# A change to a kernel

A Trainium2 kernel in raw Bass. Each change is traced through the code before it is run; then its result is given, and at the end why.

## The inputs

From the reference program:

~~~python
kernel_name = 'mk_adaln_d1_jaxref_r8_1b7f66'
_drawn_inputs = setup_inputs
def setup_inputs(seed: int=0):
    np.random.seed(seed)
    _w = jnp.asarray
    def _L0_attn_setup():
        import jax, jax.numpy as jnp
        import numpy as np
        B, T, C = (2, 256, 128)
        DIM, H = (128, 16)
        HD = DIM // H
        key = jax.random.key(seed)
        ks = jax.random.split(key, 6)
        s_in = 1.0 / np.sqrt(C)
        s_proj = 1.0 / np.sqrt(DIM)
        return {'x': jax.random.normal(ks[0], (B, T, C), dtype=jnp.float32), 'Wqkv': jax.random.normal(ks[1], (C, 3 * DIM), dtype=jnp.float32) * s_in, 'bqkv': jnp.zeros((3 * DIM,), dtype=jnp.float32), 'r_sigma': jnp.float32(0.1), 'Wproj': jax.random.normal(ks[2], (DIM, C), dtype=jnp.float32) * s_proj, 'bproj': jnp.zeros((C,), dtype=jnp.float32)}
    _L0_attn_in = _L0_attn_setup()
    def _L0_ffn_setup():
        import jax, jax.numpy as jnp
        import numpy as np
        B, T, D_IN, D_OUT = (4, 256, 128, 128)
        N_EXPERTS, N_ACTIVE = (8, 2)
        key = jax.random.key(seed)
        k1, k2, k3, k4, k5 = jax.random.split(key, 5)
        s_in = 1.0 / np.sqrt(D_IN)
        x = jax.random.normal(k1, (B, T, D_IN), dtype=jnp.float32)
        w_router = jax.random.uniform(k2, (N_EXPERTS, D_IN), jnp.float32, -s_in, s_in)
        b_router = jax.random.uniform(k3, (N_EXPERTS,), jnp.float32, -s_in, s_in)
        w_experts = jax.random.uniform(k4, (N_EXPERTS, D_OUT, D_IN), jnp.float32, -s_in, s_in)
        b_experts = jax.random.uniform(k5, (N_EXPERTS, D_OUT), jnp.float32, -s_in, s_in)
        return {'x': x, 'w_router': w_router, 'b_router': b_router, 'w_experts': w_experts, 'b_experts': b_experts}
    _L0_ffn_in = _L0_ffn_setup()
    _L0_c = _w((lambda *s: np.random.randn(*s).astype(np.float32) * 0.05)(16, 128))
    _L0_wmod = _w((lambda *s: np.random.randn(*s).astype(np.float32) * 0.05)(128, 6 * 128) * 128 ** (-0.5))
    _d = {'L0_attn_x': _L0_attn_in['x'], 'L0_attn_Wqkv': _L0_attn_in['Wqkv'], 'L0_attn_bqkv': _L0_attn_in['bqkv'], 'L0_attn_r_sigma': _L0_attn_in['r_sigma'], 'L0_attn_Wproj': _L0_attn_in['Wproj'], 'L0_attn_bproj': _L0_attn_in['bproj'], 'L0_ffn_w_router': _L0_ffn_in['w_router'], 'L0_ffn_b_router': _L0_ffn_in['b_router'], 'L0_ffn_w_experts': _L0_ffn_in['w_experts'], 'L0_ffn_b_experts': _L0_ffn_in['b_experts'], 'L0_c': _L0_c, 'L0_wmod': _L0_wmod}
    _x0 = _d['L0_attn_x']
    _d['L0_attn_x'] = jax.random.normal(jax.random.fold_in(jax.random.key(seed), 1), (16, 256, 128), dtype=_x0.dtype)
    del _x0
    return _d
def setup_inputs(seed=0):
    import zlib
    import numpy as np
    out = dict(_drawn_inputs(seed))
    spreads = {'L0_attn_bqkv': (0.0, 0.1), 'L0_attn_bproj': (0.0, 0.614)}
    factors = {'L0_ffn_b_experts': 8.0}
    for name, (base, spread) in spreads.items():
        noise = np.random.default_rng([zlib.crc32(name.encode()), seed]).standard_normal(out[name].shape)
        drawn = base * np.exp(spread * noise) if base else spread * noise
        out[name] = jnp.asarray(drawn.astype(out[name].dtype))
    for name, factor in factors.items():
        out[name] = (out[name] * factor).astype(out[name].dtype)
    return out
~~~

## The kernel

This version passes the check below. Parts that the changes do not touch are left out, as marked.

~~~python
from contextlib import ExitStack
import concourse.bass as bass
from concourse import mybir
F32 = mybir.dt.float32
F32R = mybir.dt.float32r
U32 = mybir.dt.uint32
ALU = mybir.AluOpType
ACT = mybir.ActivationFunctionType
AX = mybir.AxisListType
LN_EPS = 1e-5
GATE_MIN = 0.25
def adaln_block(nc, x, w_qkv, b_qkv, sigma, w_proj, b_proj, w_router, b_router, w_experts, b_experts, cond, w_mod, out):
    NB, T, C = x.shape
    P = 128
    NT = T // P
    NE = w_router.shape[0]
    HD = 8
    H = C // HD
    R = 4
    G = H // R
    ROWS = P // R
    VH = 40
    NC = 4
    EC = NE // NC
    STEPS = NE * NT
    HE = NE // 2
    WIDE = NB - 3
    NQKV = 3 * C
    NN = 2 * R * 2 * G
    xv = x.rearrange("b (p t) c -> b p (t c)", t=NT)
    ov = out.rearrange("b (p t) c -> b p (t c)", t=NT)
    rb_dram = nc.dram_tensor("rb_rows", [NB, 3 * C], F32).ap()
    with ExitStack() as ctx:
        def sb(name, shape, dt=F32):
            return ctx.enter_context(nc.sbuf_tensor(name, shape, dt))
        def sem(name):
            return ctx.enter_context(nc.semaphore(name))
        scores = ctx.enter_context(nc.psum_tensor("scores", [P, R, NT * T], F32))
        att_ps = ctx.enter_context(nc.psum_tensor("att_ps", [P, 512], F32))
        ffn_ps = ctx.enter_context(nc.psum_tensor("ffn_ps", [P, 512], F32))
        mid_ps = ctx.enter_context(nc.psum_tensor("mid_ps", [P, 512], F32))
        qkv_ps = ctx.enter_context(nc.psum_tensor("qkv_ps", [P, 512], F32))
        x_all = sb("x_all", [P, NB, NT * C])
        rb_all = sb("rb_all", [P, NB, 3 * C])
# ... lines 45 to 47 left out
        wqk_sb = sb("wqk_sb", [P, 2, C])
# ... lines 49 to 68 left out
        scale_col = sb("scale_col", [P, 2, NB])
        shift_col = sb("shift_col", [P, 2, NB])
# ... lines 71 to 79 left out
        nw_pick = sb("nw_pick", [P, R, G])
        nw = sb("nw", [P, R, 2, G])
        stats = sb("stats", [P, 2, 2, 6])
# ... lines 83 to 89 stand in the diff
        norm_hi = sb("norm_hi", [P, T], F32R)
        norm_parts = sb("norm_parts", [P, T], F32R)
        st = sb("st", [P, 2, G, 2 * T], F32R)
        vpad = sb("vpad", [P, 2, NT, H, VH])
# ... lines 94 to 103 left out
        eq = sb("eq", [P, NT, 2, NE])
        mask = sb("mask", [P, 2, NT, 2, NE], F32R)
# ... lines 106 to 111 stand in the diff
        ld_gate = sem("ld_gate")
        ld_x = sem("ld_x")
        ld_x0 = sem("ld_x0")
        ld_x1 = sem("ld_x1")
        ld_xb = (sem("ld_xb0"), sem("ld_xb1"))
# ... lines 117 to 126 left out
        ld_rb = (sem("ld_rb0"), sem("ld_rb1"))
        st_in = (sem("st_in0"), sem("st_in1"))
        stored = sem("stored")
# ... lines 130 to 137 left out
        vpad1_ok = sem("vpad1_ok")
# ... lines 139 to 146 left out
        mod_sb = sem("mod_sb")
# ... lines 148 to 159 left out
        wet_sb = sem("wet_sb")
        wr_sb_ok = sem("wr_sb_ok")
        bn1 = sem("bn1")
        ve1 = sem("ve1")
        rstd1 = sem("rstd1")
        xn_ok = sem("xn_ok")
        xt_ps = sem("xt_ps")
        h1_ok = sem("h1_ok")
        qk_ps = sem("qk_ps")
        qkf_ok = sem("qkf_ok")
        hi_ok = sem("hi_ok")
        lo_ok = sem("lo_ok")
        sq_ok = sem("sq_ok")
        n_ps = sem("n_ps")
        nh_ok = sem("nh_ok")
        norm_ok = sem("norm_ok")
        v_ps = sem("v_ps")
        v_ok = sem("v_ok")
        qk_a = sem("qk_a")
        qk_b = sem("qk_b")
# ... lines 180 to 186 left out
        x1_ok = sem("x1_ok")
# ... lines 188 to 192 left out
        h2_ok = sem("h2_ok")
# ... lines 194 to 198 left out
        logit_ok = sem("logit_ok")
# ... lines 200 to 204 left out
        m_sb = sem("m_sb")
        b_ps = sem("b_ps")
# ... lines 207 to 212 stand in the diff
        res_ok = sem("res_ok")
        prod_ok = sem("prod_ok")
# ... lines 215 to 217 left out
        last_ok = sem("last_ok")
        def has(b):
# ... lines 220 to 226 stand in the diff
                return (qkv_ps[:, :], scores[:, 0, :], scores[:, 1, :], scores[:, 3, :])[c]
            return (ffn_ps[:, :], att_ps[:, :], qkv_ps[:, :], scores[:, 1, :])[c]
# ... lines 229 to 235 stand in the diff
            if b < WIDE:
                return mid_ps[:, T:T + NT * C]
            return mid_ps[:, 0:NT * C] if b < NB - 1 else scores[:, 2, 0:NT * C]
# ... lines 239 to 244 left out
        def steps(b, n):
            return STEPS * b + n - (STEPS // 2 if b == NB - 1 else 0)
        hl_f = hl[:, :, :].bitcast(F32)
# ... lines 248 to 251 left out
        def _(sp):
# ... lines 253 to 257 left out
            sp.dma_start(sig[:, 0:1], sigma.partition_broadcast(1)).then_inc(ld_sig, 16)
            sp.dma_start(we_sb[:, :, :], w_experts.rearrange("e o d -> o e d")).then_inc(ld_we, 16)
            sp.dma_start(wr_sb[:, :], w_router).then_inc(ld_wr, 16)
            sp.dma_start(bp16[:, :], b_proj.partition_broadcast(NB)).then_inc(ld_bp, 16)
            sp.dma_start(wproj_sb[:, :], w_proj).then_inc(ld_proj, 16)
            sp.dma_start(br_all[:, :], b_router.partition_broadcast(P)).then_inc(ld_br, 16)
            sp.dma_start(be_sb[0:NE, :], b_experts).then_inc(ld_be, 16)
            sp.dma_start(be_sb[NE:2 * NE, :], b_experts).then_inc(ld_be, 16)
            def stack(b):
                par = b % 2
# ... lines 268 to 273 stand in the diff
                sp.dma_start(st_f[1:P:4, par, :, :], hl_f[:, 0:4:3, :]).then_inc(done, 16)
                if b > 0:
                    sp.dma_start(st_f[2:P:4, par, :, :], hl_f[:, 1:3, :]).then_inc(done, 16)
                sp.wait_ge(norm_ok, b + 1)
                if b == 0:
                    sp.dma_start(st_f[11:P:16, par, :, T:2 * T], np_f[NN // 2:NN, :]).then_inc(done, 16)
                else:
                    for t in range(NT):
                        sp.dma_start(st_f[3:P:16, par, :, t * P:(t + 1) * P], np_f[2 * t * ROWS:(2 * t + 1) * ROWS, 0:P]).then_inc(done, 16)
# ... lines 283 to 307 stand in the diff
        def _(pool):
            nc.gpsimd.memset(ident[:, :], 0.0).then_inc(ident_z, 1)
# ... lines 310 to 318 left out
            def preset(par, half):
                nc.gpsimd.tensor_copy(st[:, par, :, half * T:(half + 1) * T],
                                      ones_col[:, half:half + 1].unsqueeze(1).broadcast_to([P, G, T])).then_inc(st_ok[par], 1)
            def rsqrt(n, b, par, bn, ve_ok, rstd_ok):
                pool.wait_ge(bn, b + 1)
                nc.gpsimd.tensor_tensor(ve[:, n, :], stats[:, n, par, 2:6:3], eps[:, :], ALU.add).then_inc(ve_ok, 1)
                pool.wait_ge(ve_ok, b + 1)
                nc.gpsimd.tensor_tensor(rstd[:, n, :], ve[:, n, :], expo[:, :], ALU.pow).then_inc(rstd_ok, 1)
            def normalise(b, par):
                pool.wait_ge(rstd1, b + 1)
                for t in range(NT):
                    i = nc.gpsimd.tensor_scalar(xn[:, par, t * C:(t + 1) * C], x_all[:, b, t * C:(t + 1) * C],
                                                stats[:, 0, par, 3 * t + 1:3 * t + 2], rstd[:, 0, t:t + 1], ALU.subtract, ALU.mult)
                i.then_inc(xn_ok, 1)
            def gate(b):
                par = b % 2
# ... lines 335 to 343 stand in the diff
                nc.gpsimd.tensor_tensor(x_all[:, b, :], x_all[:, b, :], gated[:, par, :], ALU.add).then_inc(res_ok, 1)
            def weigh(k):
                par = k % 2
                pool.wait_ge(ld_rb[par], 16 * (k // 2 + 1))
                if k == 0:
                    pool.wait_ge(ld_proj, 16)
                else:
                    pool.wait_ge(proj_ps, k)
# ... lines 352 to 385 stand in the diff
                q = (b - 1) % 2
                wide = gated[:, q, :].rearrange("p (t c) -> p t c", t=NT)
                for e in range(1, NE // 2):
# ... lines 389 to 391 left out
                    nc.gpsimd.tensor_tensor(wide, wide if e > 1 else prod[:, 0, :, :], prod[:, e, :, :], ALU.add).then_inc(sum_ok, 1)
                pool.wait_ge(acc_step, steps(b, 0))
                pool.wait_ge(sum_ok, NE // 2 - 1)
                nc.gpsimd.tensor_tensor(wide, wide, acc[:, q, 0, :, :], ALU.add).then_inc(sum_ok, 1)
# ... lines 396 to 404 left out
        def _(act):
# ... lines 406 to 411 left out
            def preset():
                act.wait_ge(cols_ok, 1)
                nc.scalar.copy(st[:, 0, :, T:2 * T], ones_col[:, 1:2].unsqueeze(1).broadcast_to([P, G, T])).then_inc(st_ok[0], 1)
# ... lines 415 to 420 left out
            def high_parts():
                act.wait_ge(qkf_ok, 1)
                nc.scalar.copy(hl[:, 0:4:2, :], qkf[:, :, :]).then_inc(hi_ok, 1)
            def norm_high(b):
                act.wait_ge(n_ps, b + 1)
                nc.scalar.copy(norm_hi[norm_tile(b)], qkv_ps[norm_tile(b)]).then_inc(nh_ok, 1)
# ... lines 427 to 433 left out
            def exp(k, g, half):
                n = G * k + g
                act.wait_ge((qk_a, qk_b)[half], n + 1)
                if k > 0:
                    act.wait_ge(pv_done, n - G + 1)
                nc.scalar.activation(probs[:, g, 2 * half:2 * half + 2, :], scores[:, 2 * half:2 * half + 2, :], ACT.Exp,
                                     scale=two_sigma).then_inc((exp_a, exp_b)[half], 1)
            def start_acc(b):
# ... lines 442 to 444 left out
                nc.scalar.copy(acc[:, b % 2, 0, :, :].rearrange("p t c -> p (t c)"), b_bank(b)).then_inc(acc_init, 1)
            def heads_out(b):
                act.wait_ge(pv_done, G * (b + 1))
                nc.scalar.copy(o_sb[:, :], att_ps[:, 0:T]).then_inc(o_ok, 1)
            def second_norm(b):
                act.wait_ge(x2t_ps, b + 1)
                if b > 0:
                    act.wait_ge(h2_parts, b)
                nc.scalar.activation(h2[:, :], mid_ps[:, 0:T], ACT.Identity, bias=shift_col[:, 1, b:b + 1],
                                     scale=scale_col[:, 1, b:b + 1]).then_inc(h2_ok, 1)
# ... lines 455 to 466 stand in the diff
                    nc.scalar.mul(sig[:, 1:2], sig[:, 0:1], 2.0).then_inc(sig_ok, 1)
                    first_low_rows()
                    first_norm_rows()
                    act.wait_ge(sig_ok, 1)
# ... lines 471 to 494 stand in the diff
                exp(b, 0, 0)
                exp(b, 0, 1)
                heads_out(b - 1)
                exp(b, 1, 0)
# ... lines 499 to 534 left out
        def _(dve):
# ... lines 536 to 606 left out
            def experts(b, c):
# ... lines 608 to 625 left out
                for e in range(EC):
                    for t in range(NT):
# ... lines 628 to 630 left out
                        if j < NT and b == NB - 1:
                            dve.wait_ge(gated_ok, b - 1)
                            dve.wait_ge(mask_ok, b + 1)
                            v.tensor_scalar(acc[:, q, 0, t, :], y, m, None, ALU.mult).then_inc(acc_step, 1)
                            continue
                        if j < NT:
                            dve.wait_ge(acc_init, b - WIDE + 1)
                        else:
                            dve.wait_ge(acc_step, steps(b, j - NT + 1))
# ... lines 640 to 645 stand in the diff
                                bqk_col[:, :].unsqueeze(2).broadcast_to([P, 2, T]), ALU.add).then_inc(qkf_ok, 1)
            def high_parts(b):
                dve.wait_ge(st_in[(b - 1) % 2], stacked(b - 1))
                v.tensor_tensor(hl[:, 0:4:2, :], qkv_ps[:, :].rearrange("p (a n) -> p a n", a=2),
                                bqk_col[:, :].unsqueeze(2).broadcast_to([P, 2, T]), ALU.add).then_inc(hi_ok, 1)
            def norm_rows(b):
                dve.wait_ge(n_ps, b + 1)
                if b == 0:
                    v.tensor_copy(norm_hi[norm_tile(b)], qkv_ps[norm_tile(b)]).then_inc(nh_ok, 1)
                dve.wait_ge(nh_ok, b + 1)
                if b == 0:
                    dve.wait_ge(nw_ok, 3)
                tile = norm_tile(b)
                v.scalar_tensor_tensor(norm_parts[tile], norm_hi[tile].bitcast(F32), lo_col[tile[0], :], qkv_ps[tile],
                                       ALU.mult, ALU.add).then_inc(norm_ok, 1)
            def values(b):
                dve.wait_ge(v_ps, b + 1)
                if b == 1:
                    dve.wait_ge(vpad1_ok, 1)
                v.tensor_tensor(vpad[:, b % 2, :, :, 0:HD],
                                v_bank(b)[:, 0:NT * C].rearrange("p (t h d) -> p t h d", t=NT, d=HD),
                                bq_all[:, 2 * C:3 * C].rearrange("p (h d) -> p h d", d=HD).unsqueeze(1).broadcast_to([P, NT, H, HD]),
                                ALU.add).then_inc(v_ok, 1)
            def first_residual(b):
                dve.wait_ge(proj_ps, b + 1)
                dve.wait_ge(xp_ok, b + 1)
                v.tensor_tensor(x_all[:, b, :], p_bank(b)[:, 0:NT * C], x_all[:, b, :], ALU.add).then_inc(x1_ok, 1)
            def second_stats(b):
                dve.wait_ge(x1_ok, b + 1)
                ln_stats(1, b, b % 2, bn2)
            def normalise(b):
                par = b % 2
                dve.wait_ge(rstd2, b + 1)
                for t in range(NT):
                    i = v.tensor_scalar(x2n[:, par, t * C:(t + 1) * C], x_all[:, b, t * C:(t + 1) * C],
                                        stats[:, 1, par, 3 * t + 1:3 * t + 2], rstd[:, 1, t:t + 1], ALU.subtract, ALU.mult)
                i.then_inc(x2n_ok, 1)
# ... lines 683 to 706 stand in the diff
                i.then_inc(top_ok, 1)
                dve.wait_ge(top_ok, b + 1)
# ... lines 709 to 717 left out
            def split_weights():
                dve.wait_ge(wet_sb, 1)
                v.tensor_copy(we_hi[:, :], we_t[:, :]).then_inc(we_hi_ok, 1)
                dve.wait_ge(we_hi_ok, 1)
                v.tensor_tensor(we_lo[:, :], we_t[:, :], we_hi[:, :].bitcast(F32), ALU.subtract).then_inc(we_ok, 1)
            def first_stats(b):
                if b <= 2:
                    dve.wait_ge((ld_x, ld_x0, ld_x1)[b], 16)
                elif b >= 4:
# ... lines 727 to 745 stand in the diff
                    modulation(1)
                    gate_rows()
                    expert_weights(0)
                    queries_keys(1)
# ... lines 750 to 800 stand in the diff
                experts(b - 2, 2)
            def tail():
                b = NB - 1
                first_residual(b)
                second_stats(b)
# ... lines 806 to 811 stand in the diff
                experts(b, 1)
                par = b % 2
                dve.wait_ge(last_ps, 1)
                dve.wait_ge(acc_step, steps(b, STEPS // 2))
                wide = acc[:, par, 0, :, :].rearrange("p t c -> p (t c)")
                v.tensor_tensor(wide, wide, b_bank(b), ALU.add).then_inc(last_step, 1)
                dve.wait_ge(last_step, 1)
                v.tensor_tensor(acc[:, par, 0, :, :], acc[:, par, 0, :, :], rb_all[:, b, 2 * C:3 * C].unsqueeze(1).broadcast_to([P, NT, C]),
                                ALU.mult).then_inc(last_step, 1)
# ... lines 821 to 830 left out
        def _(pe):
            def warm_up(n, w=P, bank=None):
                for _ in range(n):
                    pe.matmul(scores[:, R - 1, 0:w] if bank is None else bank[:, 0:w], ident[:, :], ident[:, 0:w], start=True, stop=True)
# ... lines 835 to 863 left out
            def qk_scores(k, g):
# ... lines 865 to 872 left out
                for t in range(NT):
                    for r in range(R):
                        rows = slice(r * ROWS, (r + 1) * ROWS)
# ... lines 876 to 879 left out
                        if t == NT - 1 and r % 2 == 1:
                            i.then_inc((qk_a, qk_b)[r // 2], 1)
            def pv(b, g, halves=range(NT)):
                if 0 in halves:
                    pe.wait_ge(exp_a, G * b + g + 1)
                    pe.wait_ge(exp_b, G * b + g + 1)
                    if g == 0:
                        pe.wait_ge(v_ok, b + 1)
# ... lines 888 to 894 stand in the diff
                    for r in range(R):
                        heads = vpad[:, b % 2, t, r * G:(r + 1) * G, :].rearrange("p h w -> p (h w)")
                        i = pe.matmul(att_ps[r * ROWS:(r + 1) * ROWS, 0:T], heads[:, g * ROWS:(g + 1) * ROWS],
                                      probs[:, g, r, t * T:(t + 1) * T], start=(g == 0 and t == 0), stop=(g == G - 1 and t == NT - 1))
                if NT - 1 in halves:
                    i.then_inc(pv_done, 1)
            def strips(n=R):
# ... lines 902 to 922 stand in the diff
            def norms(b):
                pe.wait_ge(sq_ok, b + 1)
                if b == 0:
                    pe.wait_ge(nw_ok, 3)
                else:
                    pe.wait_ge(hi_ok, b + 1)
                rows, tokens = norm_tile(b)
# ... lines 930 to 935 left out
            def turn_x(b):
                pe.wait_ge(xn_ok, b + 1)
# ... lines 938 to 946 stand in the diff
            def project(b):
                pe.wait_ge(o_ok, b + 1)
                pe.wait_ge(wg_ok, b + 1)
                if b == 0:
                    pe.wait_ge(wet_sb, 1)
                elif b < NB - 1:
                    pe.wait_ge(logit_ok, b)
                for t in range(NT):
                    tokens = o_sb[:, t * P:(t + 1) * P]
                    for m in strips():
                        i = pe.matmul(p_bank(b)[m, t * C:(t + 1) * C], tokens[:, m], wg[:, :], start=True, stop=True)
# ... lines 958 to 963 stand in the diff
                    pe.wait_ge(acc_init, b - WIDE)
                for t in range(NT):
                    i = pe.transpose(mid_ps[:, t * P:(t + 1) * P], x2n[:, b % 2, t * C:(t + 1) * C], ident[:, :])
# ... lines 967 to 972 stand in the diff
                        i = pe.matmul(mid_ps[m, t * NE:(t + 1) * NE], tokens[:, m], wr_t[:, :], start=True, stop=True)
                i.then_inc(r_ps, 1)
            def turn_mask(b):
                if b == 0:
# ... lines 977 to 984 stand in the diff
                for t in range(NT):
                    i = pe.transpose(m_bank(b)[:, t * P:(t + 1) * P].bitcast(F32R),
                                     mask[:, b % 2, t, :, :].rearrange("p a e -> p (a e)"), ident_r[:, :])
                i.then_inc(m_ps, 1)
# ... lines 989 to 996 stand in the diff
                    i = pe.matmul(b_bank(b)[:, t * C:(t + 1) * C], mask_t[:, t * P:(t + 1) * P], be_parts[:, :],
                                  start=b < NB - 1 or t == 0, stop=b < NB - 1)
                if b < NB - 1:
                    i.then_inc(b_ps, 1)
# ... lines 1001 to 1006 left out
            def experts(b, c):
                if c == 0:
# ... lines 1009 to 1019 stand in the diff
                elif b == NB - 2 and c == 0:
                    pe.wait_ge(acc_step, steps(b - 1, 3 * EC * NT))
                elif b == NB - 1 and c == 3:
                    pe.wait_ge(acc_step, steps(b - 1, EC * NT))
# ... lines 1024 to 1060 left out
            def step(k):
# ... lines 1062 to 1064 left out
                if k == -2:
                    turn_x(0)
# ... lines 1067 to 1114 stand in the diff
                qk_scores(b, 1)
                expert_bias(b - 3)
# ... lines 1117 to 1174 left out
~~~

## The check

Each version is built for the chip and then run in the instruction-level simulator with its race detector on. The run must end, and the outputs must be finite and agree with the reference within bounds. A version can fail by a data race, a semaphore race, a deadlock, NaN or inf, wrong values, a read of memory that it has not written, or a refusal by the build. The simulator fills memory that was never written with NaN and refuses most reads of bytes that still belong to an earlier tile.

## Change 1, to the kernel above

~~~diff
--- before.py
+++ after.py
@@ -83,7 +83,7 @@
         ve = sb("ve", [P, 2, NT])
         rstd = sb("rstd", [P, 2, NT])
         xn = sb("xn", [P, 2, NT * C])
-        h1 = sb("h1", [P, T])
+        h1 = sb("h1", [P, 2, T])
         qkf = sb("qkf", [P, 2, T])
         sq = sb("sq", [P, 2, T])
         hl = sb("hl", [P, 4, T], F32R)
@@ -106,6 +106,7 @@
         mask_t = sb("mask_t", [2 * NE, T], F32R)
         acc = sb("acc", [P, 2, 2, NT, C])
         gated = sb("gated", [P, 2, NT * C])
+        bias_sb = sb("bias_sb", [P, NT * C])
         prod = sb("prod", [P, NE, NT, C])
         ld_c = sem("ld_c")
         ld_mod = sem("ld_mod")
@@ -207,6 +208,7 @@
         acc_init = sem("acc_init")
         bias_in = sem("bias_in")
         both_ok = sem("both_ok")
+        bias_out = sem("bias_out")
         f_ps = sem("f_ps")
         acc_step = sem("acc_step")
         gated_ok = sem("gated_ok")
@@ -220,7 +222,7 @@
             return 0 <= b < NB
         def f_bank(b, c):
             if b <= NB - 4:
-                return (qkv_ps, ffn_ps, att_ps if b < NB - 4 else qkv_ps, ffn_ps)[c][:, :]
+                return ((att_ps, qkv_ps, ffn_ps, att_ps) if b < NB - 4 else (qkv_ps, ffn_ps, qkv_ps, ffn_ps))[c][:, :]
             if b == NB - 3:
                 return (qkv_ps, ffn_ps)[c % 2][:, :]
             if b == NB - 2:
@@ -229,7 +231,7 @@
         def x_bank(b):
             return qkv_ps[:, 0:T] if b < 2 else mid_ps[:, T:2 * T]
         def v_bank(b):
-            return qkv_ps if b > 0 else ffn_ps
+            return ffn_ps
         def p_bank(b):
             return mid_ps if b < NB - 1 else scores[:, 2, :]
         def b_bank(b):
@@ -268,6 +270,9 @@
                 done = st_in[par]
                 if b < 2:
                     sp.wait_ge(st_ok[b], 2)
+                else:
+                    sp.wait_ge(qk_a, G * (b - 1))
+                    sp.wait_ge(qk_b, G * (b - 1))
                 sp.wait_ge(hi_ok, b + 1)
                 sp.dma_start(st_f[0:P:4, par, :, :], hl_f[:, 0:4:2, :]).then_inc(done, 16)
                 sp.wait_ge(lo_ok, b + 1)
@@ -283,25 +288,27 @@
                         sp.dma_start(st_f[11:P:16, par, :, T + t * P:T + (t + 1) * P],
                                      np_f[(2 * t + 1) * ROWS:(2 * t + 2) * ROWS, 0:P]).then_inc(done, 16)
             def step(k):
-                if has(k + 1):
+                if has(k) and has(k + 1):
+                    sp.dma_start(rb_all[:, k + 1, :], rb_dram[k + 1].partition_broadcast(P)).then_inc(ld_rb[(k + 1) % 2], 16)
+                if k >= 0 and has(k + 4):
+                    sp.dma_start(x_all[:, k + 4, :], xv[k + 4]).then_inc(ld_xb[k % 2], 16)
+                if k <= 1:
                     stack(k + 1)
+                if k >= 1 and has(k + 2):
+                    stack(k + 2)
                 if k == -1:
                     sp.dma_start(x_all[:, 2:4, :], xv[2:4].rearrange("b p n -> p b n")).then_inc(ld_x1, 16)
                     sp.wait_ge(gates_ok, 2)
                     sp.dma_start(rb_dram, rb16[:, :]).then_inc(st_rb, 16)
                     sp.wait_ge(st_rb, 16)
                     sp.dma_start(rb_all[:, 0, :], rb_dram[0].partition_broadcast(P)).then_inc(ld_rb[0], 16)
-                if has(k) and has(k + 1):
-                    sp.dma_start(rb_all[:, k + 1, :], rb_dram[k + 1].partition_broadcast(P)).then_inc(ld_rb[(k + 1) % 2], 16)
-                if k >= 0 and has(k + 4):
-                    sp.dma_start(x_all[:, k + 4, :], xv[k + 4]).then_inc(ld_xb[k % 2], 16)
-                if has(k - 3):
-                    if k - 3 == NB - 1:
+                if has(k - 4):
+                    if k - 4 == NB - 1:
                         sp.wait_ge(last_ok, 1)
                     else:
-                        sp.wait_ge(res_ok, k - 2)
-                    sp.dma_start(ov[k - 3], x_all[:, k - 3, :]).then_inc(stored, 16)
-            for k in range(-1, NB + 3):
+                        sp.wait_ge(res_ok, k - 3)
+                    sp.dma_start(ov[k - 4], x_all[:, k - 4, :]).then_inc(stored, 16)
+            for k in range(-1, NB + 4):
                 step(k)
             sp.wait_ge(stored, 16 * NB)
         @block.gpsimd
@@ -335,9 +342,11 @@
                 wide = gated[:, par, :].rearrange("p (t c) -> p t c", t=NT)
                 pool.wait_ge(acc_step, STEPS * (b + 1))
                 if b < WIDE:
-                    pool.wait_ge(bias_in, b + 1)
                     nc.gpsimd.tensor_tensor(wide, acc[:, par, 0, :, :], acc[:, par, 1, :, :], ALU.add).then_inc(both_ok, 1)
                     pool.wait_ge(both_ok, b + 1)
+                    pool.wait_ge(bias_in, b + 1)
+                    nc.gpsimd.tensor_tensor(gated[:, par, :], gated[:, par, :], bias_sb[:, :], ALU.add).then_inc(bias_out, 1)
+                    pool.wait_ge(bias_out, b + 1)
                 nc.gpsimd.tensor_tensor(wide, wide if b < WIDE else acc[:, par, 0, :, :],
                                         rb_all[:, b, 2 * C:3 * C].unsqueeze(1).broadcast_to([P, NT, C]), ALU.mult).then_inc(gated_ok, 1)
                 pool.wait_ge(gated_ok, b + 1)
@@ -352,34 +361,41 @@
                 nc.gpsimd.tensor_tensor(wg[:, :], wproj_sb[:, :], rb_all[:, k, 0:C], ALU.mult).then_inc(wg_ok, 1)
                 xs = x_all[:, k, :].rearrange("p (t c) -> p t c", t=NT)
                 nc.gpsimd.tensor_tensor(xs, xs, rb_all[:, k, C:2 * C].unsqueeze(1).broadcast_to([P, NT, C]), ALU.add).then_inc(xp_ok, 1)
+            def first_norm(b):
+                rsqrt(0, b, b % 2, bn1, ve1, rstd1)
+                normalise(b, b % 2)
+            def parts(b):
+                pool.wait_ge(qkf_ok, b + 1)
+                nc.gpsimd.tensor_tensor(sq[:, :, :], qkf[:, :, :], qkf[:, :, :], ALU.mult).then_inc(sq_ok, 1)
+                pool.wait_ge(hi_ok, b + 1)
+                nc.gpsimd.tensor_tensor(hl[:, 1:4:2, :], qkf[:, :, :], hl_f[:, 0:4:2, :], ALU.subtract).then_inc(lo_ok, 1)
             def step(k):
-                par = k % 2
-                if k < 0:
-                    rsqrt(0, k + 2, par, bn1, ve1, rstd1)
-                    if k == -1:
-                        normalise(k + 2, par)
-                        pool.wait_ge(norm_ok, 1)
-                        preset(1, 0)
-                        preset(1, 1)
-                        nc.gpsimd.memset(vpad[:, 1, :, :, :].rearrange("p t h w -> p (t h w)"), 0.0).then_inc(vpad1_ok, 1)
-                if has(k + 1) and k >= 0:
-                    pool.wait_ge(qkf_ok, k + 2)
-                    nc.gpsimd.tensor_tensor(sq[:, :, :], qkf[:, :, :], qkf[:, :, :], ALU.mult).then_inc(sq_ok, 1)
-                    pool.wait_ge(hi_ok, k + 2)
-                    nc.gpsimd.tensor_tensor(hl[:, 1:4:2, :], qkf[:, :, :], hl_f[:, 0:4:2, :], ALU.subtract).then_inc(lo_ok, 1)
+                if k == -2:
+                    rsqrt(0, 0, 0, bn1, ve1, rstd1)
+                    return
+                if k == -1:
+                    first_norm(1)
+                    pool.wait_ge(norm_ok, 1)
+                    preset(1, 0)
+                    preset(1, 1)
+                    nc.gpsimd.memset(vpad[:, 1, :, :, :].rearrange("p t h w -> p (t h w)"), 0.0).then_inc(vpad1_ok, 1)
+                    return
+                if k <= 1:
+                    parts(k + 1)
+                if has(k + 2):
+                    first_norm(k + 2)
+                weigh(k)
+                if has(k - 4):
+                    gate(k - 4)
+                if k > 0 and has(k + 2):
+                    parts(k + 2)
                 if has(k - 1):
                     rsqrt(1, k - 1, (k + 1) % 2, bn2, ve2, rstd2)
-                if has(k + 2) and k >= 0:
-                    rsqrt(0, k + 2, par, bn1, ve1, rstd1)
-                    normalise(k + 2, par)
-                if has(k - 3):
-                    gate(k - 3)
-                if has(k):
-                    weigh(k)
             def tail():
                 b = NB - 1
                 rsqrt(1, b, b % 2, bn2, ve2, rstd2)
                 pool.wait_ge(x2n_ok, NB)
+                gate(b - 3)
                 gate(b - 2)
                 pool.wait_ge(h2_hi_ok, NB)
                 nc.gpsimd.tensor_tensor(h2_lo[:, b % 2, :], h2[:, :], h2_hi[:, b % 2, :].bitcast(F32), ALU.subtract).then_inc(h2_parts, 1)
@@ -455,12 +471,18 @@
             def mask_rows(b):
                 act.wait_ge(m_ps, b + 1)
                 nc.scalar.copy(mask_t[:, :], mid_ps[0:2 * NE, 0:T]).then_inc(m_sb, 1)
+            def keep_bias(b):
+                act.wait_ge(b_ps, b + 1)
+                if b > 0:
+                    act.wait_ge(bias_out, b)
+                nc.scalar.copy(bias_sb[:, :], b_bank(b)).then_inc(bias_in, 1)
+            def first_norm(b):
+                act.wait_ge(xt_ps, b + 1)
+                if b == 0:
+                    act.wait_ge(mod_sb, 2)
+                nc.scalar.activation(h1[:, b % 2, :], x_bank(b), ACT.Identity, bias=shift_col[:, 0, b:b + 1],
+                                     scale=scale_col[:, 0, b:b + 1]).then_inc(h1_ok, 1)
             def step(k):
-                if has(k):
-                    exp(k, 0, 0)
-                    exp(k, 0, 1)
-                if has(k - 1):
-                    heads_out(k - 1)
                 if k == -1:
                     high_parts()
                     act.wait_ge(ld_sig, 16)
@@ -471,24 +493,33 @@
                     nc.scalar.reg_load(two_sigma, sig[0:1, 1:2].bitcast(U32))
                     act.wait_ge(ld_be, 32)
                     nc.scalar.copy(be_hi[:, :], be_sb[:, :]).then_inc(be_hi_ok, 1)
-                if has(k):
-                    exp(k, 1, 0)
-                    exp(k, 1, 1)
-                if has(k + 1) and k >= 0:
+                if k < 0:
+                    first_norm(k + 2)
+                    return
+                exp(k, 0, 0)
+                exp(k, 0, 1)
+                if has(k - 1):
+                    heads_out(k - 1)
+                if k > 1:
                     norm_high(k + 1)
-                if has(k):
-                    exp(k, 2, 0)
-                    exp(k, 2, 1)
-                if has(k):
-                    exp(k, 3, 0)
-                    exp(k, 3, 1)
-                if has(k + 2):
-                    act.wait_ge(xt_ps, k + 3)
-                    if k == -2:
-                        act.wait_ge(mod_sb, 2)
-                    nc.scalar.activation(h1[:, :], x_bank(k + 2), ACT.Identity, bias=shift_col[:, 0, k + 2:k + 3],
-                                         scale=scale_col[:, 0, k + 2:k + 3]).then_inc(h1_ok, 1)
-                if has(k - 1):
+                exp(k, 1, 0)
+                exp(k, 1, 1)
+                if k <= 1:
+                    norm_high(k + 1)
+                if has(k - 4):
+                    keep_bias(k - 4)
+                if has(k - 2):
+                    second_norm(k - 2)
+                if k > 0 and has(k + 2):
+                    first_norm(k + 2)
+                exp(k, 2, 0)
+                exp(k, 2, 1)
+                exp(k, 3, 0)
+                exp(k, 3, 1)
+                if k == 0:
+                    first_norm(k + 2)
+                if k == NB - 2:
+                    keep_bias(k - 3)
                     second_norm(k - 1)
             def last():
                 b = NB - 1
@@ -640,6 +671,8 @@
                         v.scalar_tensor_tensor(acc[:, q, 0, t, :], y, m, acc[:, q, 0, t, :], ALU.mult, ALU.add).then_inc(acc_step, 1)
             def queries_keys(b):
                 dve.wait_ge(qk_ps, b + 1)
+                if b >= 2:
+                    dve.wait_ge(lo_ok, b)
                 if b == 0:
                     dve.wait_ge(bqk_ok, 1)
                 v.tensor_tensor(qkf[:, :, :], qkv_ps[:, :].rearrange("p (a n) -> p a n", a=2),
@@ -683,24 +716,24 @@
             def mask_rows(b):
                 dve.wait_ge(m_ps, b + 1)
                 v.tensor_copy(mask_t[:, :], m_bank(b)).then_inc(m_sb, 1)
-            def add_bias(b):
+            def keep_bias(b):
                 dve.wait_ge(b_ps, b + 1)
-                dve.wait_ge(acc_step, STEPS * (b + 1))
-                wide = acc[:, b % 2, 1, :, :].rearrange("p t c -> p (t c)")
-                v.tensor_tensor(wide, wide, b_bank(b), ALU.add).then_inc(bias_in, 1)
+                dve.wait_ge(bias_out, b)
+                v.tensor_copy(bias_sb[:, :], b_bank(b)).then_inc(bias_in, 1)
             def split_h2(b):
                 par = b % 2
                 dve.wait_ge(h2_ok, b + 1)
                 v.tensor_copy(h2_hi[:, par, :], h2[:, :]).then_inc(h2_hi_ok, 1)
                 dve.wait_ge(h2_hi_ok, b + 1)
                 v.tensor_tensor(h2_lo[:, par, :], h2[:, :], h2_hi[:, par, :].bitcast(F32), ALU.subtract).then_inc(h2_parts, 1)
-            def choose(b):
+            def take_logits(b):
                 dve.wait_ge(r_ps, b + 1)
                 if b == 0:
                     dve.wait_ge(ld_br, 16)
                     dve.wait_ge(slot_ok, 1)
                 v.tensor_tensor(logit[:, :, :], mid_ps[:, 0:NT * NE].rearrange("p (t e) -> p t e", t=NT),
                                 br_all[:, :].unsqueeze(1).broadcast_to([P, NT, NE]), ALU.add).then_inc(logit_ok, 1)
+            def choose(b):
                 dve.wait_ge(logit_ok, b + 1)
                 for t in range(NT):
                     i = v.max(top[:, t, :], logit[:, t, :])
@@ -727,19 +760,16 @@
                     dve.wait_ge(ld_xb[b % 2], 16 * (b // 2 - 1))
                 ln_stats(0, b, b % 2, bn1)
             def step(k):
-                if has(k - 3):
-                    experts(k - 3, 1)
-                if k < 0:
-                    first_stats(k + 2)
                 if k == -2:
+                    first_stats(0)
                     silu()
                     first_normalise()
                     modulation(0)
+                    return
                 if k == -1:
+                    first_stats(1)
                     bias_columns()
-                if k == -1:
-                    queries_keys(k + 1)
-                if k == -1:
+                    queries_keys(0)
                     first_parts()
                     norm_rows(0)
                     values(0)
@@ -750,51 +780,57 @@
                     high_parts(1)
                     expert_weights(1)
                     return
-                if k == -2:
-                    return
+                if k == 0:
+                    first_stats(2)
+                if k == 1:
+                    queries_keys(2)
+                    high_parts(2)
                 if has(k + 1):
-                    if k > 0:
-                        queries_keys(k + 1)
-                        high_parts(k + 1)
+                    norm_rows(k + 1)
+                if has(k - 3):
+                    mask_rows(k - 3)
+                    experts(k - 3, 0)
+                    experts(k - 3, 1)
+                    experts(k - 3, 2)
+                if has(k - 2):
+                    take_logits(k - 2)
+                if has(k - 3):
+                    experts(k - 3, 3)
+                if k > 0 and has(k + 2):
+                    queries_keys(k + 2)
+                    high_parts(k + 2)
+                if has(k - 1):
+                    first_residual(k - 1)
+                    second_stats(k - 1)
                 if has(k - 2):
                     choose(k - 2)
-                if has(k - 3):
-                    experts(k - 3, 2)
-                if has(k - 1):
-                    first_residual(k - 1)
                 if has(k + 1):
-                    norm_rows(k + 1)
-                if has(k - 1):
-                    second_stats(k - 1)
-                if has(k + 2):
-                    first_stats(k + 2)
-                if has(k - 3):
-                    experts(k - 3, 3)
+                    values(k + 1)
+                if has(k + 3):
+                    first_stats(k + 3)
+                if has(k - 2):
+                    split_h2(k - 2)
                 if has(k - 1):
                     normalise(k - 1)
-                if has(k + 1):
-                    values(k + 1)
-                if has(k - 2):
-                    split_h2(k - 2)
-                if has(k - 3):
-                    add_bias(k - 3)
                 if k == 0:
                     split_weights()
-                if has(k - 2):
+                if k == NB - 2:
                     mask_rows(k - 2)
                     experts(k - 2, 0)
             def last():
                 b = NB - 1
                 experts(b - 3, 1)
+                take_logits(b - 2)
                 choose(b - 2)
                 experts(b - 3, 2)
                 first_residual(b - 1)
+                keep_bias(b - 3)
                 second_stats(b - 1)
                 split_h2(b - 2)
                 normalise(b - 1)
                 experts(b - 3, 3)
-                add_bias(b - 3)
                 experts(b - 2, 0)
+                take_logits(b - 1)
                 choose(b - 1)
                 split_h2(b - 1)
                 experts(b - 2, 1)
@@ -806,6 +842,7 @@
                 experts(b - 2, 3)
                 normalise(b)
                 experts(b - 1, 2)
+                take_logits(b)
                 choose(b)
                 experts(b - 1, 3)
                 experts(b, 0)
@@ -888,7 +925,7 @@
                         if b > 0:
                             pe.wait_ge(o_ok, b)
                             if 3 <= b < NB - 1:
-                                pe.wait_ge(acc_step, STEPS * (b - 3) + 3 * EC * NT)
+                                pe.wait_ge(acc_step, STEPS * (b - 2))
                         else:
                             pe.wait_ge(wr_sb_ok, 1)
                 for t in halves:
@@ -902,21 +939,25 @@
                 return [slice(j * (P // n), (j + 1) * (P // n)) for j in range(n)]
             def qk_rows(b):
                 pe.wait_ge(h1_ok, b + 1)
-                if b >= 4:
-                    pe.wait_ge(acc_step, STEPS * (b - 4) + EC * NT)
+                if b >= 5:
+                    pe.wait_ge(acc_step, STEPS * (b - 5) + 2 * HE)
                 elif b >= 2:
-                    pe.wait_ge(v_ok, b)
+                    pe.wait_ge(norm_ok, b)
                 if b == 0:
                     pe.wait_ge(wqk_ok, 1)
                 for a in range(2):
                     for m in strips():
-                        i = pe.matmul(qkv_ps[m, a * T:(a + 1) * T], wqk_sb[:, a, m], h1[:, :], start=True, stop=True)
+                        i = pe.matmul(qkv_ps[m, a * T:(a + 1) * T], wqk_sb[:, a, m], h1[:, b % 2, :], start=True, stop=True)
                 i.then_inc(qk_ps, 1)
             def values(b):
-                if b > 0:
-                    pe.wait_ge(norm_ok, b + 1)
+                if b == 1:
+                    pe.wait_ge(wet_sb, 1)
+                elif b >= 4:
+                    pe.wait_ge(acc_step, STEPS * (b - 4) + 3 * HE)
+                elif b > 1:
+                    pe.wait_ge(v_ok, b)
                 for t in range(NT):
-                    tokens = h1[:, t * P:(t + 1) * P]
+                    tokens = h1[:, b % 2, t * P:(t + 1) * P]
                     for m in strips():
                         i = pe.matmul(v_bank(b)[m, t * C:(t + 1) * C], tokens[:, m], wqkv_sb[:, 2 * C:3 * C], start=True, stop=True)
                 i.then_inc(v_ps, 1)
@@ -938,9 +979,14 @@
                 if b == 1:
                     pe.wait_ge(v_ok, b)
                     pe.wait_ge(norm_ok, b)
-                elif b > 3:
-                    if b > 4:
-                        pe.wait_ge(bias_in, b - 4)
+                if b == 2:
+                    pe.wait_ge(wet_sb, 1)
+                if b > 3:
+                    pe.wait_ge(x1_ok, b - 3)
+                if b > 4:
+                    pe.wait_ge(logit_ok, b - 4)
+                if b > 5:
+                    pe.wait_ge(bias_in, b - 5)
                 for t in range(NT):
                     i = pe.transpose(x_bank(b)[:, t * P:(t + 1) * P], xn[:, b % 2, t * C:(t + 1) * C], ident[:, :])
                 i.then_inc(xt_ps, 1)
@@ -958,6 +1004,8 @@
                 i.then_inc(proj_ps, 1)
             def turn_x2(b):
                 pe.wait_ge(x2n_ok, b + 1)
+                if b > 0:
+                    pe.wait_ge(logit_ok, b)
                 if 2 <= b < WIDE + 2:
                     pe.wait_ge(bias_in, b - 1)
                 if b > WIDE:
@@ -967,6 +1015,8 @@
                 i.then_inc(x2t_ps, 1)
             def router(b):
                 pe.wait_ge(h2_ok, b + 1)
+                if b < WIDE:
+                    pe.wait_ge(h1_ok, min(b + 5, NB))
                 for t in range(NT):
                     tokens = h2[:, t * P:(t + 1) * P]
                     for m in strips(R if b < NB - 1 else 1):
@@ -977,8 +1027,7 @@
                     pe.wait_ge(ident_r_ok, 1)
                 pe.wait_ge(mask_ok, b + 1)
                 if b < WIDE:
-                    if b > 0:
-                        pe.wait_ge(acc_step, steps(b, 0))
+                    pe.wait_ge(v_ok, b + 4)
                 elif b < NB - 2:
                     pe.wait_ge(x1_ok, b + 2)
                     pe.wait_ge(bias_in, b)
@@ -989,8 +1038,10 @@
             def expert_bias(b):
                 pe.wait_ge(m_sb, b + 1)
                 if b < WIDE:
-                    pe.wait_ge(h1_ok, min(b + 5, NB))
                     pe.wait_ge(logit_ok, b + 2)
+                    pe.wait_ge(x1_ok, min(b + 3, NB - 2))
+                    if b == WIDE - 1:
+                        pe.wait_ge(h2_ok, b + 2)
                 if b == 0:
                     pe.wait_ge(be_ok, 1)
                 for t in range(NT):
@@ -1009,11 +1060,17 @@
                     pe.wait_ge(h2_parts, b + 1)
                     if b == 0:
                         pe.wait_ge(we_ok, 1)
-                if b <= NB - 4 and c == 0:
-                    pe.wait_ge(v_ok, b + 4)
-                elif b <= NB - 4 and c == 2 and b < NB - 4:
+                if b < NB - 4 and c == 0:
                     pe.wait_ge(o_ok, b + 3)
-                elif b <= NB - 4 and c == 1:
+                elif b < NB - 4 and c == 1:
+                    pe.wait_ge(norm_ok, b + 5)
+                elif b < NB - 4 and c == 2:
+                    pe.wait_ge(m_sb, b + 1)
+                elif b < NB - 4:
+                    pe.wait_ge(acc_step, steps(b, HE))
+                elif b == NB - 4 and c == 0:
+                    pe.wait_ge(norm_ok, NB)
+                elif b == NB - 4 and c == 1:
                     pe.wait_ge(m_sb, b + 1)
                 elif b <= NB - 3:
                     pe.wait_ge(acc_step, steps(b, (c - 1) * EC * NT))
@@ -1067,48 +1124,52 @@
                     warm_up(2)
                     return
                 qk_scores(k, 0)
-                if has(k + 1):
+                if k <= 1:
                     qk_rows(k + 1)
                 if has(k - 1):
-                    pv(k - 1, 2, (1,))
-                if has(k - 1):
+                    pv(k - 1, 2)
                     pv(k - 1, 3)
+                if k > 1:
+                    norms(k + 1)
+                qk_scores(k, 1)
+                if k <= 1:
+                    norms(k + 1)
+                if has(k - 4):
+                    expert_bias(k - 4)
+                if has(k - 3):
+                    turn_mask(k - 3)
+                    experts(k - 3, 0)
+                    experts(k - 3, 1)
+                    experts(k - 3, 2)
+                if has(k - 2):
+                    turn_x2(k - 2)
+                if k > 0 and has(k + 2):
+                    turn_x(k + 2)
+                if has(k - 3):
+                    experts(k - 3, 3)
+                qk_scores(k, 2)
                 if has(k - 2):
                     router(k - 2)
-                qk_scores(k, 1)
-                if k == 0:
-                    pe.wait_ge(wr_sb_ok, 1)
-                    warm_up(3, P, att_ps)
-                if has(k - 3):
-                    expert_bias(k - 3)
-                    experts(k - 3, 2)
-                    experts(k - 3, 3)
+                if k > 0 and has(k + 2):
+                    qk_rows(k + 2)
+                values(k + 1)
                 if has(k - 1):
                     project(k - 1)
-                if has(k + 1):
-                    norms(k + 1)
+                qk_scores(k, 3)
+                pv(k, 0)
+                pv(k, 1)
                 if k == 0:
-                    warm_up(2, P, att_ps)
-                qk_scores(k, 2)
-                pv(k, 0)
-                if has(k + 1):
-                    values(k + 1)
-                pv(k, 1)
-                qk_scores(k, 3)
-                pv(k, 2, (0,))
-                if has(k - 2):
+                    turn_x(k + 2)
+                if k == NB - 2:
+                    expert_bias(k - 3)
                     turn_mask(k - 2)
                     experts(k - 2, 0)
-                if has(k - 1):
                     turn_x2(k - 1)
-                if has(k + 2):
-                    turn_x(k + 2)
-                if has(k - 2):
                     experts(k - 2, 1)
             def last():
                 b = NB - 1
                 qk_scores(b, 0)
-                pv(b - 1, 2, (1,))
+                pv(b - 1, 2)
                 router(b - 2)
                 pv(b - 1, 3)
                 experts(b - 3, 2)
~~~

### Trace

1. The diff, hunk by hunk.
- `h1` gets two halves; `bias_sb` and semaphore `bias_out` are new.
- `f_bank` becomes att/qkv/ffn/att for b < 12 and qkv/ffn/qkv/ffn for b = 12. `v_bank` is always `ffn_ps`.
- SP: `stack` gains `qk_a`/`qk_b` waits. The `rb_all` and `x_all` loads move ahead of `stack`, `stack(k+2)` starts at k = 1, and stores come one step later.
- Pool: `gate` adds `bias_sb`, and `step` is reordered with `parts`, `first_norm`, `weigh` and `gate(k-4)`.
- ACT: `keep_bias`, `first_norm`, new order.
- DVE: `lo_ok` wait in `queries_keys`, `add_bias` replaced by `keep_bias`, `take_logits` split off, new order.
- PE: waits in `pv`, `qk_rows`, `values`, `turn_x`, `turn_x2`, `router`, `turn_mask`, `expert_bias` and `experts`, and a new step order.
Constants: NB 16, WIDE 13, G 4, STEPS 16, HE 4, EC 2.

2. `h1` halves. `first_norm(b)` writes half b%2, last read by `values(b-2)`. In step k, ACT writes b = k+2 after waiting `xt_ps` k+3. That count comes from `turn_x(k+2)`, which PE issues after the previous step's `values(k)`. PE matmuls complete in program order, so the half is free. At k = 0, `turn_x(2)` follows `values(1)`, so the half of `values(0)` is free too.

3. `bias_sb`. The writer is `keep_bias(b)`, which waits `bias_out` b. The reader is `gate(b)`, which waits `bias_in` b+1. At k = 4, ACT writes b = 0 and Pool's `gate(0)` reads it. At k = 14, ACT keeps b = 10 and then 11 after `bias_out` 11, which `gate(10)` gives in Pool step 14. DVE keeps b = 12 in `last` after `bias_out` 12, from `gate(11)` = `gate(b - 4)`. Pool's part for b = 15 is `step(15)` or a left-out line; its `has(k - 4)` form supplies 11. All operands are SBUF for Pool, so they are legal.

4. `ffn_ps`. `values(k+1)` waits `acc_step` 16(k-3)+12, so chunks 0 to 2 of `experts(k-3)` have been read. Chunk 2 waits `m_sb` b+1. `turn_mask(k-3)` waits `v_ok` k+1, which is the read of `values(k)`. The `m_bank` body is left out; ffn fits the waits, but nothing rests on that here.

5. `att_ps`. `experts(k-3,0)` waits `o_ok` k, which is `heads_out(k-1)`. Chunk 3 waits `steps(b, HE)`, so chunk 0 has been read. `pv(k,0)` waits `acc_step` 16(k-2), so all sixteen steps of b = k-3 are done. That bank is covered.

6. `qkv_ps`. `qk_rows(k+2)` for b = 6 waits 16·1+8, so chunk 1 of `experts(1)` has been read. Chunk 1 itself waits `norm_ok` b+5 = k+2, meaning `norm_rows(k+1)`, which DVE runs before `experts(k-3,0)`. This order holds.

7. Does the engine order form a cycle? In step k, DVE's `take_logits(k-2)` needs `router(k-2)`. PE reaches that after `experts(k-3,3)`, which needs only `acc_step` from chunk 0, already past on DVE. `router` also needs `h1_ok` k+3, and ACT gives that before `exp(k,2)`. `qk_scores(k,2)` needs only earlier exps. `high_parts(k+2)` needs `stack(k+1)`, whose last wait is `norm_ok` k+2 from the start of the same DVE step. Pool's `weigh(k)` needs `proj_ps` k, and `project(k-1)` needs `logit_ok` k-1, given before `first_residual`. No cycle shows.

8. The moved `rb_all` load. In SP step k, `sp.dma_start(rb_all[:, k + 1, :], ...).then_inc(ld_rb[(k + 1) % 2], 16)` now comes first and has no wait of its own. The reader is `pool.wait_ge(ld_rb[par], 16 * (k // 2 + 1))` in `weigh(k)`. Is the wait for row k-1 over before row k+1 starts on the same semaphore?
- Middle trip, k = 5: row 6 goes on `ld_rb[0]`, and the previous user is row 4, awaited in `weigh(4)`. SP has passed `stack(6)` in step 4, which waits `lo_ok` 7. Pool gives that in `parts(6)` of step 4, after `weigh(4)`. Ordered.
- k = 2: row 3 follows `stack(3)` of step 1. Its `lo_ok` 4 comes from `parts(3)` under `if k > 0`, after `weigh(1)`. Ordered.
- k = 1: row 2 goes on `ld_rb[0]`, used by row 0 in step -1. Step 0 held only the waits of `stack(1)`: `st_ok[1]` 2, `hi_ok` 2, `lo_ok` 2 and `norm_ok` 2. Pool step 0 runs `parts(1)` first (`lo_ok` reaches 2), then `first_norm(2)`, then `weigh(0)`. So `lo_ok` 2 precedes the wait for row 0.

9. Can another of those waits close the gap of k = 1? `norm_ok` 2 comes from `norm_rows(1)`, fed by `norms(1)` (`sq_ok` 2, `hi_ok` 2) and `norm_high(1)`. None needs `wg_ok` or `xp_ok`, the products of `weigh(0)`; these are first used by `project(0)` and `first_residual(0)` in step 1. SP never waits on `ld_rb[0]`. Before the change, row 2 came after `stack(2)`, whose `lo_ok` 3 followed `weigh(0)` on Pool. The move removed that order. Both 16s on `ld_rb[0]` can therefore be outstanding at the wait for 16. The Trainium skill (DMA: Bandwidth & Descriptors) says completion is not FIFO per issuing engine, and that two DMAs in flight sharing a semaphore can let a wait pass before the first has fully landed. The shared SP queue does not close it.

10. `ld_xb` at its new place. Step 2 loads `x_all[6]` on `ld_xb[0]`, last used by row 4, awaited in `first_stats(4)` of DVE step 1. SP has passed `norm_ok` 4 in `stack(3)`, from DVE step 2. That one is ordered.

11. `mid_ps`. PE issues `turn_x2(k-2)` into columns 0 to 255, then `turn_x(k+2)` into 256 to 511 of the same bank. ACT now reads columns 0 to 255 in `second_norm(k-2)` on `x2t_ps` and, for k > 2, `h2_parts`, before `first_norm(k+2)`. Formerly ACT awaited `xt_ps` first. `turn_x(4)` at k = 2 waits `xn_ok` 5 and `x1_ok` 1, with no `h2_ok`. A PE write and an ACT read of one bank and the same quadrants are thus unordered. The Trainium skill (PSUM — Partial Sum Buffer) says such a pair collides even at disjoint columns. The fault repeats for k = 2 to 13.

12. Ranking. The unordered `ld_rb[0]` increment exists on every schedule as a missing order and is met first, at SP step 1 against `weigh(0)`. The `mid_ps` bank conflict follows at step 2. Values would probably still be right. The forecast is a semaphore race on `ld_rb[0]`, with the bank conflict as the second candidate.

Verdict before the run: it fails with a semaphore race (chance of passing: 12 in 100).

### Result

The version failed with a semaphore race.

~~~text
SemaphoreRace: SP (I-90) increments semaphore 118:ld_rb0 from 16 to 32 and is not ordered after Pool (I-356)'s wait for it >= 16, which can be met by SP (I-76) (incremented it to 16) and also by this update: on hardware the wait may pass after either.
~~~

## Trying a fix

Steps 8 and 9: SP I-90 is row 2's load, raising ld_rb0 from 16 to 32; Pool I-356 is the wait in `weigh(0)`; SP I-76 is row 0's load. The load must follow `wg_ok` k. Step 11's `mid_ps` conflict is mended too, with `h2_ok`.

~~~diff
--- before.py
+++ after.py
@@ -290,4 +290,6 @@
             def step(k):
                 if has(k) and has(k + 1):
+                    if k > 0:
+                        sp.wait_ge(wg_ok, k)
                     sp.dma_start(rb_all[:, k + 1, :], rb_dram[k + 1].partition_broadcast(P)).then_inc(ld_rb[(k + 1) % 2], 16)
                 if k >= 0 and has(k + 4):
@@ -984,4 +986,5 @@
                 if b > 3:
                     pe.wait_ge(x1_ok, b - 3)
+                    pe.wait_ge(h2_ok, b - 3)
                 if b > 4:
                     pe.wait_ge(logit_ok, b - 4)
~~~

`wg_ok` k comes from `weigh(k-1)`, behind its wait on the same `ld_rb`, so row k+1 follows it. `h2_ok` b-3 comes from `second_norm(b-4)`, so `turn_x(b)` writes `mid_ps` after that read. Neither wait closes a cycle: `weigh(0)` needs only loads and work already issued, and `second_norm` needs `x2t_ps` issued just before. The risk is a second fault in the unprinted end of PE and Pool or in `m_bank`. Chance of passing: 72 in 100.

The patched version passed the check.

The run confirms that the wait for `wg_ok` k closes the `ld_rb0` race; the patched version was not run on a chip. The patch cures it: a count given after the wait in `weigh(k - 1)` now precedes row k+1. Only step 1 needs it, and there the load of row 5 and `stack(2)` are held too. No run tested the `h2_ok` hunk alone; it gives up the overlap of `turn_x(k + 2)` with `second_norm(k - 2)`.

## Why change 1 failed

The rule, from the message, is that the second increment must be ordered after the wait for 16; being ordered after the first increment would also do, but SP never awaits row 0's landing.

Before the change, row 2 stood behind `stack(2)`, whose `lo_ok` 3 came from Pool after `weigh(0)`.

A chip could be harmed: the two loads may be in flight together, so `weigh(0)` could read row 0 unlanded (not run).

The trace in hindsight. The forecast was right. Step 8 decided it, and step 9 found no other wait that closes the gap. The counts in steps 8 to 10 hold on recount.

Step 12's "Values would probably still be right" is a guess that no run shows. Step 3 leans on a left-out line for Pool's step 15, and step 4 leaves the body of `m_bank` open.

The result confirms only the `ld_rb0` race. Step 11's `mid_ps` conflict was not reported. The patched version orders that pair all the same, as `turn_x` now awaits `h2_ok`, but its pass does not show that the check would have refused the version without it.

To carry over. When a DMA that shares a semaphore with an earlier DMA is moved ahead of a block of waits on its queue, check for every reuse, the first included, that the later DMA is still ordered after the consumer's wait for the earlier count, or after the earlier DMA's own increment; middle trips may be ordered where the first is not.
